# A change to a kernel

A Trainium2 kernel in raw Bass. Each change is traced through the code before it is run; then its result is given, and at the end why.

## The inputs

From the reference program:

~~~python
kernel_name = 'mk_adj_preln_d4_adj_256_5be0ea'
~~~

The reference program's inputs, by name, type and shape:

~~~text
x: float32 [4096, 256]
adj: int32 [4096, 4096]
L0_gnn_W: float32 [256, 256]
L0_gnn_a: float32 [4, 128]
L1_gnn_W: float32 [256, 256]
L1_gnn_a: float32 [512, 1]
L2_gnn_weights: float32 [4, 256, 64]
L2_gnn_biases: float32 [4, 64]
L2_gnn_phis: float32 [4, 128, 1]
L3_gnn_Wq: float32 [256, 256]
L3_gnn_bq: float32 [256]
L3_gnn_Wk: float32 [256, 256]
L3_gnn_bk: float32 [256]
L3_gnn_Wv: float32 [256, 256]
L3_gnn_bv: float32 [256]
~~~

## The kernel

This version passes the check below. Parts that the changes do not touch are left out, as marked.

~~~python
import concourse.bass as bass
from concourse import mybir
from contextlib import ExitStack
F32 = mybir.dt.float32
BF16 = mybir.dt.bfloat16
FP8 = mybir.dt.float8e4
I32 = mybir.dt.int32
I16 = mybir.dt.int16
ALU = mybir.AluOpType
ACT = mybir.ActivationFunctionType
AX = mybir.AxisListType.X
P = 128
N = 4096
D = 256
T = N // P
SLOTS = 24
KT = 9
# ... lines 18 to 35 left out
        self.ring = 5 if n == 3 else RING
        self.cols = 2 * D if n == 3 else D + heads
        self.row = D + heads + SLOTS // 2 if n == 1 else self.cols
        self.slot = max(self.row, D + 2 * heads)
LAYERS = [Layer(0, 4, 0.2, 1e30), Layer(1, 1, 0.01, 9e15), Layer(2, 4, 0.2, 1e9), Layer(3, 4, None, None)]
# ... lines 41 to 47 left out
        self.sem, self.n = sem, 0
# ... lines 49 to 75 left out
class Dense:
    def __init__(self, nc, ctx, own, io):
        self.io = io
        sem = lambda n: ctx.enter_context(nc.semaphore("g_" + n))
# ... lines 80 to 82 left out
        sb = lambda n, s, d=F32: own.enter_context(nc.sbuf_tensor("d_" + n, s, d))
        dr = lambda n, s: nc.dram_tensor("d_" + n, s, F32).ap()
# ... lines 85 to 145 left out
    def scalar(self, e):
# ... lines 147 to 152 left out
        for L in LAYERS:
# ... lines 154 to 157 left out
            with e.Fori(0, T) as i:
# ... lines 159 to 167 left out
                else:
                    H = L.heads
# ... lines 170 to 181 left out
            with e.Fori(0, T) as i:
# ... lines 183 to 195 left out
                for h in range(L.heads):
                    at = v0 + self.mask_steps(L) + hv * h
# ... lines 198 to 211 left out
    def vector(self, e):
        st, x, h, pr, y = self.st, self.x, self.h, self.pr, self.y
        c16, a16, mk, wx, bx, ab = self.c16, self.a16, self.mk, self.wx, self.bx, self.ab
        ps = self.ps
        ld, v0, a0, p0 = 0, 0, 0, 0
        for L in LAYERS:
# ... lines 218 to 239 left out
            with e.Fori(0, T) as i:
# ... lines 241 to 251 left out
                e.tensor_scalar(h[:], x[:], st[:, 6:7], st[:, 10:11], ALU.subtract, ALU.mult).then_inc(self.vec)
# ... lines 253 to 270 left out
            with e.Fori(0, T) as i:
                done = lambda n: e.wait_ge(self.vec, i * av + n)
                e.wait_ge(self.load, i * (16 * al) + 16 * (ld + first + self.head_loads(L)))
                if L.n == 3:
                    e.tensor_copy(c16[:], self.adj[:]).then_inc(self.vec)
                    for g in range(8):
                        e.wait_ge(self.mat, i * ap + (p0 + g + 1))
                        e.tensor_scalar(mk[:, 512 * g:512 * g + 512], ps[3 + g % 2][:], -1.0, 10000.0, ALU.add,
                                        ALU.mult).then_inc(self.vec)
                else:
# ... lines 281 to 286 left out
                    e.tensor_scalar(mk[:], mk[:], -1.0, L.big, ALU.add, ALU.mult).then_inc(self.vec)
                v = v0 + self.mask_steps(L)
                p = p0 + (8 if L.n == 3 else 0)
                for hh in range(H):
                    done(v)
                    if L.n == 3:
                        for g in range(8):
                            e.wait_ge(self.mat, i * ap + (p + g + 1))
                            e.scalar_tensor_tensor(c16[:, 512 * g:512 * g + 512], ps[5 + g % 2][:], 0.125,
                                                   mk[:, 512 * g:512 * g + 512], ALU.mult, ALU.add).then_inc(self.vec)
                        v, p = v + 8, p + 8
                    else:
# ... lines 299 to 301 left out
                        e.scalar_tensor_tensor(c16[:], c16[:], L.slope, c16[:], ALU.mult, ALU.max).then_inc(self.vec)
# ... lines 303 to 308 left out
                    e.tensor_scalar(st[:, 1:2], st[:, 0:1], -1.0, None, ALU.mult).then_inc(self.vec)
# ... lines 310 to 317 left out
                    e.tensor_scalar(y[:, hd * hh:hd * hh + hd], ps[2][:, 0:hd], st[:, 3:4], None,
                                    ALU.mult).then_inc(self.vec)
# ... lines 320 to 334 left out
    def tensor(self, e):
        ps, c16, a16 = self.ps, self.c16, self.a16
# ... lines 337 to 339 left out
        for L in LAYERS:
# ... lines 341 to 344 left out
            with e.Fori(0, T) as i:
# ... lines 346 to 357 left out
                if L.n == 3:
                    e.wait_ge(self.vec, i * nv + (v0 + 9))
                    for j in range(2):
                        for k in range(2):
                            at = D * j + P * k
# ... lines 363 to 367 left out
            with e.Fori(0, T) as i:
                if L.n == 3:
                    for g in range(8):
                        e.wait_ge(self.vec, i * av + (v0 + (1 if g < 2 else g)))
                        for k in range(4):
                            at = 512 * g + P * k
# ... lines 374 to 377 left out
                for h in range(H):
# ... lines 379 to 389 left out
                    for g in range(8):
                        e.wait_ge(self.vec, i * av + (v + 2 + max(0, g - 1)))
                        for k in range(4):
                            at = 512 * g + P * k
# ... lines 394 to 403 left out
class Sparse:
    def __init__(self, nc, ctx, io, ps):
        self.io, self.ps = io, ps
        sem = lambda n: ctx.enter_context(nc.semaphore("s_" + n))
        two = lambda n: [sem(n + "0"), sem(n + "1")]
        self.v = sem("v")
        self.vs = Steps(self.v)
        self.made, self.copied = sem("made"), sem("copied")
        self.adj_in, self.x_in = [sem(f"adj{n}") for n in range(4)], [sem(f"x{n}") for n in range(8)]
        self.w_in, self.w_ok, self.bs_in, self.bs_ok = sem("w_in"), sem("w_ok"), sem("bs_in"), sem("bs_ok")
        self.gw_in, self.squared, self.normsq, self.rooted_w = sem("gw_in"), sem("sq"), sem("nsq"), sem("rw")
        self.shifted_w, self.conv, self.keyed = sem("sw"), sem("conv"), sem("keyed")
        self.piled, self.worded, self.found = sem("piled"), sem("worded"), sem("found")
        self.lists, self.lists_out, self.ruled, self.offset = sem("lists"), sem("lists_out"), sem("ruled"), sem("off")
        self.voted, self.votes, self.flagged, self.flag = sem("voted"), sem("votes"), sem("flagged"), sem("flag")
        self.iotas, self.begun, self.signed, self.spanned = sem("iotas"), sem("begun"), sem("signed"), sem("spanned")
        self.split, self.rowed, self.taken, self.listed = sem("split"), sem("rowed"), sem("taken"), sem("listed")
        self.rel_t, self.irt_ok, self.seg_ok, self.seg_in = sem("rel_t"), sem("irt"), sem("seg_ok"), sem("seg_in")
# ... lines 422 to 429 stand in the diff
        self.lessened, self.weighed, self.apart, self.S_ok, self.agg = (sem(n) for n in ("less", "wei", "apart", "S", "agg"))
        self.evac, self.x_new, self.ex_in, self.ex_out = sem("evac"), sem("x_new"), sem("ex_in"), sem("ex_out")
        self.missed_ok, self.met_sum, self.sym_ok, self.sym = sem("missed"), sem("met"), sem("sym_ok"), sem("sym")
        self.summed, self.warmed = sem("summed"), sem("warmed")
        self.zed, self.own_in = sem("zed"), [sem(f"own{n}") for n in range(4)]
        self.out = sem("out")
        dr = lambda n, s, d=F32: nc.dram_tensor("s_" + n, s, d).ap()
# ... lines 437 to 443 stand in the diff
        self.count = sb("count", [P, P])
        self.xs = sb("xs", [P, T, D])
        self.ST = sb("ST", [P, T, EC], FP8)
        ji = sb("ji", [P, T * SLOTS])
# ... lines 448 to 454 left out
        self.sr = sb("sr", [P, 16])
        self.alone, self.first = sb("alone", [P, T]), sb("first", [P, T, KT])
# ... lines 457 to 468 stand in the diff
            self.wx, self.bx = s2("wx", [P, 2, 3 * D + 8]), s2("bx", [1, 3 * D + 8])
            self.tb = s2("tb", [P, 4 * 268])
            self.tbt = self.tb[:].rearrange("p (j n) -> p j n", j=4)
            self.hb = s2("hb", [P, 2, D])
            self.hT = s2("hT", [P, 2, 2, P])
            with ExitStack() as own:
                s2 = lambda n, s, d=F32: sb(n, s, d, own)
                self.adj = s2("adj", [P, 4, 8, 512], I32)
                self.a8 = s2("a8", [P, 2, 8, 512], FP8)
                self.bits_f, self.bits_i = s2("bits_f", [P, 8]), s2("bits_i", [P, 8], I32)
                self.bits = s2("bits", [P, 9], BF16)
                self.wrow_f, self.wrow = s2("wrow_f", [1, T, 9]), s2("wrow", [1, 9 * T], BF16)
                self.keys, self.piles = s2("keys", [P, 2, 4, 256]), s2("piles", [P, 2, 4, T])
                self.w24 = s2("w24", [P, 4, SLOTS])
                self.wi, self.wf, self.base = s2("wi", [P, 96], I32), s2("wf", [P, 96]), s2("base", [P, 96])
# ... lines 484 to 488 left out
            with ExitStack() as own:
                s2 = lambda n, s, d=F32: sb(n, s, d, own)
                s2("under", [P, 6 * KT * LAYERS[0].slot])
                self.rh = [s2("rh0", [P, T, 26], BF16), s2("rh1", [P, T, 26], BF16)]
                self.kk, self.jv = s2("kk", [P, 4 * KT]), s2("jv", [P, 4 * KT])
                self.eix, self.i24 = s2("eix", [P, KT]), s2("i24", [P, SLOTS])
                u = s2("u", [P, 2 * EC + T * 26 + 4 * KT * SLOTS])
# ... lines 496 to 498 left out
                self.eq = u[:, 2 * EC + T * 26:2 * EC + T * 26 + 4 * KT * SLOTS].rearrange("p (c s) -> p c s", c=4 * KT)
                self.segb, self.seg = u[0:T, 0:FW // 2].bitcast(BF16), u[0:T, EC:EC + FW]
                self.irt = u[0:T, 2 * EC + T * 26 + 4 * KT * SLOTS - EC:]
        with ExitStack() as own:
# ... lines 503 to 509 stand in the diff
            self.sx = s2("sx", [P, 2 * KT * 8])
            self.rc = s2("rc", [P, 2, 8])
            self.own, self.hit, self.missed = s2("own", [P, 2, 20]), s2("hit", [P, 20]), s2("missed", [P, 20])
    def bank(self, b, a=0, n=512):
        return self.ps[:, 512 * b + a:512 * b + a + n]
    def rows(self, L, t, n=1):
# ... lines 516 to 521 stand in the diff
        return (2 * n, 2 * n + 1) if n < 15 else (n + 15,)
    def group(self, t):
        return t // 2 if t < 30 else t - 15
    def units(self, l, m):
        return m if l == 0 else 17 * l - 1 + m
# ... lines 527 to 530 left out
    def pcols(self, L, n=1):
# ... lines 532 to 539 left out
    def out_bank(self, L, t):
        H = L.heads
# ... lines 542 to 551 left out
    def sp_dma(self, e, out, src, sem):
        e.dma_start(out, src, allow_slow_non_contiguous=True).then_inc(sem, 16)
# ... lines 554 to 588 left out
    def sp_d0(self, e, L, n):
# ... lines 590 to 593 left out
        self.sp_dma(e, self.d0[0:HS * c * H, G % 2, :], wide(src, 1, H), self.d0_in[G % 2])
    def sp_own(self, e, L, t):
# ... lines 596 to 601 left out
        self.sp_dma(e, self.mine[:, t % 4, :], self.tab_d[L.n][P * t:P * t + P, a:a + D], self.own_in[t % 4])
    def sp_q_load(self, e, t):
# ... lines 604 to 615 stand in the diff
        self.sp_dma(e, self.io["out"].rearrange("(t p) d -> p t d", p=P)[:, t[0]:t[-1] + 1, :],
                    self.xs[:, t[0]:t[-1] + 1, :], self.out)
    def sp_layer(self, e, L, lo, hi):
        if lo == 0:
            self.sp_d0(e, L, 0)
            if L.n < 3:
                e.wait_ge(self.projected, T * (L.n + 1))
                self.sp_weights(e, LAYERS[L.n + 1])
            if L.n == 2:
                e.wait_ge(self.sym_ok, 1)
                self.sp_dma(e, self.sym_d, self.sym_i(), self.sym)
            if L.n == 2:
                e.wait_ge(self.bs_ok, 1)
                self.sp_dma(e, self.bs[1:2, :], self.bias_part(1), self.bs_in)
# ... lines 630 to 695 left out
    def gp_gather(self, e, L, t):
        gb, s = self.rows(L, t), t % L.ring
# ... lines 698 to 701 left out
        if t >= L.ring:
            e.wait_ge(self.agg, T * L.n + t - L.ring + 1)
# ... lines 704 to 706 left out
    def gp_layer(self, e, L, lo, hi):
        if lo == 0:
# ... lines 709 to 712 left out
            for t in range(L.ring):
                if L.n == 3 and t == 1:
                    e.wait_ge(self.q_proj, T)
                    e.wait_ge(self.zed, 17)
# ... lines 717 to 719 left out
    def act_look(self, e):
        e.wait_ge(self.made, 3)
        e.activation(self.onesb[:], self.ones[0:3, :], ACT.Copy).then_inc(self.copied)
        e.wait_ge(self.shifted_w, 1)
        e.activation(self.bits[:, 0:8], self.bits_i[:].bitcast(F32), ACT.Copy).then_inc(self.copied)
        e.activation(self.bits[:, 8:9], self.ones[:, 0:1], ACT.Copy).then_inc(self.copied)
        e.wait_ge(self.made, 9)
        e.activation(self.wrow[:], self.wrow_f[:].rearrange("p r w -> p (r w)"), ACT.Copy).then_inc(self.copied)
        for q in range(32):
# ... lines 729 to 732 left out
            e.activation(self.a8[:, q % 2], self.adj[:, r], ACT.Copy, saturate=False).then_inc(self.conv)
# ... lines 734 to 746 left out
            if q == 19:
# ... lines 748 to 751 left out
                e.activation(w[0:1, 0, :], self.bank(5)[0:1, :], ACT.Sqrt, scale=256.0).then_inc(self.rooted_w)
# ... lines 753 to 755 left out
    def act_keys(self, e, s):
# ... lines 757 to 760 left out
        e.activation(self.keys[:, s % 2].rearrange("p j (r w) -> p j r w", w=8), words[:, :, :, 0:8],
                     ACT.Copy).then_inc(self.keyed)
        e.activation(self.piles[:, s % 2], words[:, :, :, 8], ACT.Copy).then_inc(self.keyed)
    def act_hidden4(self, e, m):
# ... lines 765 to 767 left out
        for j in range(2):
            t = 2 * m + j
            e.activation(self.hb[:, j, :], self.xs[:, t, :], ACT.Relu, bias=st[:, 44 + t % 4:45 + t % 4],
                         scale=st[:, 40 + t % 4:41 + t % 4]).then_inc(self.hidden)
# ... lines 772 to 784 left out
    def act_hidden(self, e, l, m):
        st = self.stat
        e.wait_ge(self.normed, self.norms(l, m) + 1)
        if l == 1:
            if m >= 2:
                old = self.group(self.tiles(m)[0] - 4)
                e.wait_ge(self.tab_out[old % 2], self.stored(1, old))
                e.wait_ge(self.si_ok, self.units(1, m - 1))
        else:
            e.wait_ge(self.turned, self.units(l, m))
        for t in self.tiles(m):
            j = t % 2
            h = self.tbt[:, t % 4, 0:D] if l == 1 else self.hb[:, j, :]
            e.activation(h, self.xs[:, t, :], ACT.Relu, bias=st[:, 22 + j:23 + j],
                         scale=st[:, 20 + j:21 + j]).then_inc(self.hidden)
    def act_turned(self, e, l, m):
        t = (2 * m, 2 * m + 1) if l == 0 else self.tiles(m)
        a, b = t[0] % 2, t[-1] % 2 + 1
        e.wait_ge(self.turned, self.units(l, m) + 1)
        e.wait_ge(self.projected, T * l + t[0])
        if l == 3:
            e.wait_ge(self.q_proj, t[0])
        e.activation(self.hT[:, a:b].rearrange("p j k m -> p (j k m)"), self.bank(6, D * a, D * (b - a)),
                     ACT.Copy).then_inc(self.hT_ok)
# ... lines 809 to 811 left out
    def act_row(self, e, l, m, t):
        L = LAYERS[l]
        H = L.heads
        cols = D + 2 * H
        tiles = (2 * m, 2 * m + 1) if l == 0 else self.tiles(m)
        e.wait_ge(self.projected, T * l + t + 1)
        if l == 3:
            kv = self.tb[:, 512 * (t % 2):512 * (t % 2) + 512]
            if t >= 2:
                e.wait_ge(self.tab_out[t % 2], self.stored(3, t - 2))
                e.wait_ge(self.zed, self.group(t - 2) + 1)
# ... lines 823 to 825 left out
            e.activation(kv, self.bank(7), ACT.Copy).then_inc(self.tabbed)
# ... lines 827 to 830 left out
        if t == tiles[0] and m >= 2:
# ... lines 832 to 834 left out
            e.wait_ge(self.si_ok, self.units(l, m - 1))
        if l == 1:
            e.activation(self.hw(m)[:, t % 2, :], self.bank(7, 0, D), ACT.Copy)
            e.activation(self.tbt[:, t % 4, D:cols], self.bank(7, D, 2 * H), ACT.Copy).then_inc(self.tabbed)
        else:
            e.activation(self.tbt[:, t % 4, 0:cols], self.bank(7, 0, cols), ACT.Copy).then_inc(self.tabbed)
        if t == tiles[-1]:
            e.wait_ge(self.tabbed, T * l + t + 1)
            a = tiles[0] % 4
# ... lines 844 to 863 stand in the diff
    def act_distance(self, e, L, t):
        g = T * L.n + t
        if g == 0:
            e.wait_ge(self.listed, 8)
        if g >= 2:
            e.wait_ge(self.agg, g - 1)
        for U in range(3 * g, 3 * g + 3):
            for i in range(3):
                k = 3 * (U % 3) + i
                m = e.activation(self.s_part(U)[:, i, :], self.count[:], ACT.Square, bias=self.irel[:, t, k:k + 1], scale=-1.0)
            m.then_inc(self.apart)
    def act_equal(self, e, L, t):
        g = T * L.n + t
        for U in range(3 * g, 3 * g + 3):
            e.wait_ge(self.apart, U + 1)
            e.activation(self.s_part(U), self.s_part(U), ACT.Relu, bias=self.ones[:, 0:1], scale=-4.0).then_inc(self.S_ok)
    def act_exp(self, e, L, n):
        H, G, tiles = L.heads, 17 * L.n + n, self.tiles(n)
# ... lines 882 to 887 left out
        both = self.sc[:, G % 2, :, 0:KT * H * len(tiles)].rearrange("p b (k t h) -> p k t b h", k=KT, h=H)
# ... lines 889 to 892 left out
    def act_scale(self, e, L, t):
        g, j, H = T * L.n + t, t % 2, L.heads
        before = T * max(L.n - 1, 0) + t - 1
# ... lines 896 to 899 left out
        if L.n == 3:
            mine = self.mine[:, t % 4, :]
            for h in range(H):
                hd = slice(L.hd * h, L.hd * h + L.hd)
                e.activation(mine[:, hd], mine[:, hd], ACT.Copy, scale=self.rc[:, j, 4 + h:5 + h])
        for h in range(H):
            m = e.activation(y[:, L.hd * h:L.hd * h + L.hd], ov[:, L.hd * h:L.hd * h + L.hd], ACT.Copy,
                             scale=self.rc[:, j, h:h + 1])
        m.then_inc(self.evac)
        if L.n == 0:
            em = self.em[:, j, :]
            e.wait_ge(self.evac, g + 1)
            e.activation(em, y, ACT.Relu, scale=-1.0).then_inc(self.ex_in)
            e.wait_ge(self.ex_in, t + 1)
# ... lines 914 to 921 stand in the diff
                self.act_last_step(e, n)
            elif n < 15:
                self.act_step(e, L, n)
            else:
                self.act_end(e, L, n)
    def act_step(self, e, L, n):
# ... lines 928 to 935 stand in the diff
        if n:
            self.act_turned(e, l, n - 1)
        self.act_equal(e, L, t + 2)
        if scale:
# ... lines 940 to 942 left out
        self.act_exp(e, L, n + 1)
        self.act_root(e, l, n)
# ... lines 945 to 957 stand in the diff
            self.act_turned(e, l, 14)
            self.act_row(e, l, 14, 28)
            self.act_exp(e, L, 16)
# ... lines 961 to 967 stand in the diff
            self.act_scale(e, L, 31)
        self.act_rows(e, l, 15)
        self.act_root(e, l, 16)
        self.act_hidden(e, l, 16)
        self.act_turned(e, l, 16)
# ... lines 973 to 980 stand in the diff
            self.act_onehot(e, L, 30)
            self.act_exp(e, L, 15)
# ... lines 983 to 985 left out
            self.act_scale(e, L, 29)
            return
# ... lines 988 to 996 stand in the diff
        wx, bx, tmp, vs, H = self.wx, self.bx, self.tmp, self.vs, L.heads
        e.wait_ge(self.w_in, 16 * sum(LOADS[0:L.n + 1]))
        if L.n == 3:
# ... lines 1000 to 1002 left out
            e.tensor_tensor(b, b, self.bs[0:1, :], ALU.subtract).then_inc(self.v)
# ... lines 1004 to 1006 left out
            e.tensor_tensor(b, b, self.bias_part(1), ALU.subtract).then_inc(self.v)
# ... lines 1008 to 1012 left out
        for s in (1, 0):
            dst = D + (H if s == 0 else 0)
            e.tensor_tensor(prod, wx[:, :, 0:D], wide(ab[:, s, :], 1, 2), ALU.mult).then_inc(self.v)
# ... lines 1016 to 1019 left out
            if L.n == 2:
                e.tensor_tensor(prod[0:1, 0, :], bx[0:1, 0:D], ab[0:1, s, :], ALU.mult).then_inc(self.v)
# ... lines 1022 to 1042 left out
    def vec_norm(self, e, l, m):
# ... lines 1044 to 1050 left out
        e.scalar_tensor_tensor(st[:, 22 + a:22 + b], mv[:, a:b, 0], -1.0, st[:, 20 + a:20 + b], ALU.mult,
                               ALU.mult).then_inc(self.normed)
    def vec_split(self, e, src, r, si, last):
# ... lines 1054 to 1056 left out
        e.tensor_tensor(r, src, si[0], ALU.subtract).then_inc(self.v)
# ... lines 1058 to 1060 left out
        e.tensor_tensor(si[2], r, si[1], ALU.subtract).then_inc(last)
    def vec_si(self, e, l, m):
        L, vs = LAYERS[l], self.vs
        tiles = (2 * m, 2 * m + 1) if l == 0 else self.tiles(m)
        H, a, c, t0 = L.heads, tiles[0] % 4, len(tiles), tiles[0]
        tb = self.tbt[:, a:a + c, :]
        z = tb[:, :, D + 2 * H:D + 3 * H]
        r = self.sr[:, 0:2 * c * H].rearrange("p (j h) -> p j h", j=c)
        e.wait_ge(self.tabbed, T * l + tiles[-1] + 1)
        e.tensor_tensor(z, tb[:, :, D:D + H], tb[:, :, D + H:D + 2 * H], ALU.add).then_inc(self.v)
        e.wait_ge(self.v, vs.up())
        e.scalar_tensor_tensor(z, z, L.slope, z, ALU.mult, ALU.max).then_inc(self.v)
        e.wait_ge(self.v, vs.up())
        if l == 1:
            x = self.xs[:, t0:t0 + c, :]
            e.tensor_tensor(x, x, self.hw(m)[:, t0 % 2:t0 % 2 + c], ALU.add)
        self.vec_split(e, tb[:, :, D + H:D + 3 * H], r, [self.si3[:, t0:t0 + c, n, 0:2 * H] for n in range(3)], self.si_ok)
    def vec_z(self, e, m):
        vs, t = self.vs, self.tiles(m)
        a, c, t0 = t[0] % 2, len(t), t[0]
        prod = self.tmp[:, 1, :].rearrange("p (j d) -> p j d", j=2)[:, 0:c]
        k = self.tb[:, 0:1024].rearrange("p (j n) -> p j n", j=2)[:, a:a + c, 0:D]
# ... lines 1083 to 1088 stand in the diff
        e.tensor_reduce(z, prod.rearrange("p j (h d) -> p j h d", h=4), AX, ALU.add).then_inc(self.v)
        e.wait_ge(self.v, vs.up())
# ... lines 1091 to 1109 stand in the diff
        e.wait_ge(self.v, self.vs.up())
        e.tensor_scalar(self.bits_i[:], self.bits_i[:], 23, None, ALU.logical_shift_left).then_inc(self.shifted_w)
        self.vec_weights(e, LAYERS[0])
        for s in range(9):
            if s < 8:
                self.vec_norm4(e, s)
            if s:
                self.vec_words(e, s - 1)
                self.vec_si(e, 0, 2 * s - 2)
                self.vec_decode(e, s - 1)
                if s < 8:
                    self.vec_si(e, 0, 2 * s - 1)
# ... lines 1122 to 1126 left out
    def vec_norm4(self, e, s):
# ... lines 1128 to 1143 left out
        e.scalar_tensor_tensor(st[:, 44:48], mv[:, :, 0], -1.0, st[:, 40:44], ALU.mult, ALU.mult).then_inc(self.normed)
    def vec_largest(self, e, to, values):
        vs, at = self.vs, [0] * 4
        for step in range(5):
            for j in range(4):
                if step:
                    e.wait_ge(self.v, at[j])
# ... lines 1151 to 1161 left out
    def vec_decode(self, e, s):
# ... lines 1163 to 1174 left out
        e.tensor_scalar(base, wf, 16.0, -134.0, ALU.mult, ALU.add).then_inc(self.v)
        vs.up()
        e.tensor_tensor(rest, K, wf, ALU.subtract).then_inc(self.v)
        e.wait_ge(self.v, vs.up())
        for i in range(DEEP):
# ... lines 1180 to 1182 left out
            if i < DEEP - 1:
                e.tensor_tensor(rest3, rest3, top[:, :, i, :], ALU.subtract).then_inc(self.v)
# ... lines 1185 to 1189 left out
        e.scalar_tensor_tensor(self.cand[:].rearrange("p j c -> p (j c)"), all_(exp[:]), 0.0, all_(top[:]), ALU.is_gt,
                               ALU.mult).then_inc(self.v)
        e.wait_ge(self.v, vs.up())
    def vec_pick(self, e, s):
# ... lines 1194 to 1201 left out
        e.tensor_tensor(flat, lst, wide(sm[:, 0, of], 2, SLOTS), ALU.is_equal).then_inc(self.v)
# ... lines 1203 to 1205 left out
    def vec_bound(self, e):
# ... lines 1207 to 1209 left out
        e.scalar_tensor_tensor(b, b, -1.0, b, ALU.mult, ALU.max).then_inc(self.v)
# ... lines 1211 to 1213 left out
        e.tensor_tensor(b[:, 0:D], b[:, 0:D], b[:, D:2 * D], ALU.mult).then_inc(self.v)
# ... lines 1215 to 1221 left out
    def vec_decide(self, e):
# ... lines 1223 to 1227 left out
        e.tensor_scalar(sm[:, 4, :], self.bank(0, T, T), float(EC + P), None, ALU.is_le).then_inc(self.v)
        vs.up()
        e.tensor_scalar(sm[:, 5, :], self.bank(0, 0, T), sm[:, 0, 0:1], 1.0, ALU.subtract, ALU.add).then_inc(self.v)
# ... lines 1231 to 1248 left out
    def vec_prepare(self, e):
# ... lines 1250 to 1252 left out
        e.tensor_scalar(sm[:, 7, :], sm[:, 5, :], -1.0, 0.5, ALU.mult, ALU.add).then_inc(self.begun)
# ... lines 1254 to 1256 left out
        e.tensor_tensor(some, lst, wide(sm[:, 0, :], 2, SLOTS), ALU.is_gt).then_inc(self.v)
        e.wait_ge(self.v, vs.up())
        e.tensor_tensor(some, some, lst, ALU.mult).then_inc(self.v)
        e.wait_ge(self.v, vs.up())
        e.tensor_tensor(some[:, :, 0:SLOTS - 1], some[:, :, 0:SLOTS - 1], lst[:, :, 1:SLOTS], ALU.max).then_inc(self.v)
# ... lines 1262 to 1267 left out
        e.tensor_tensor(rh[1][:], rl, rh[0][:], ALU.subtract).then_inc(self.split)
        for t in range(4):
            self.vec_span(e, t)
    def vec_edges(self, e):
# ... lines 1272 to 1274 left out
        for g in range(8):
# ... lines 1276 to 1282 left out
            e.tensor_tensor(kk4, wide(self.eix[:], 1, 4), B[:, :, :, 24], ALU.subtract).then_inc(self.v)
# ... lines 1284 to 1309 left out
    def vec_scores(self, e, L, n):
        vs, H, G, tiles = self.vs, L.heads, 17 * L.n + n, self.tiles(n)
# ... lines 1312 to 1314 left out
        both = self.sx[:, 0:KT * c * w]
# ... lines 1316 to 1326 left out
        if L.n < 3:
# ... lines 1328 to 1332 left out
            e.scalar_tensor_tensor(flat, flat, L.slope, flat, ALU.mult, ALU.max).then_inc(self.v)
# ... lines 1334 to 1344 left out
    def vec_dots(self, e, t):
        L, n = LAYERS[3], self.group(t)
# ... lines 1347 to 1350 left out
        e.wait_ge(self.gat[t % L.ring], self.landed(L, t))
        for c in range(6):
            x = 5 * t + c
            part = lambda x: self.tmp[:, x % 3, :].rearrange("p (k d) -> p k d", k=2)[:, 0:2 if x % 5 < 4 else 1]
            if c < 5:
                e.wait_ge(self.q_exp, x + 1)
                if x >= 3:
                    e.wait_ge(self.dotted, x - 2)
                e.tensor_tensor(part(x), self.bank((0, 6, 7)[x % 3]).rearrange("p (k d) -> p k d", k=2)[:, 0:2 if c < 4 else 1],
                                g4[:, 0, 2 * c:min(2 * c + 2, KT), 0:D], ALU.mult).then_inc(self.q_mul)
            if c:
                e.wait_ge(self.q_mul, x)
# ... lines 1363 to 1386 left out
    def vec_mutual(self, e, n):
        vs, L, tiles = self.vs, LAYERS[1], self.tiles(n)
# ... lines 1389 to 1391 left out
        met = self.met[:, 0:KT * c * SLOTS].rearrange("p (c s) -> p c s", s=SLOTS)
        irel = self.irel[:, t0:t0 + c, :].rearrange("p t k -> p (t k)")
        own, hit = self.own[:, 1, 0:KT * c], self.hit[:, 0:KT * c]
        e.wait_ge(self.iotas, 5)
        e.scalar_tensor_tensor(own, irel, float(P * t0), self.own[:, 0, 0:KT * c], ALU.add, ALU.add).then_inc(self.v)
        e.wait_ge(self.v, vs.up())
        e.wait_ge(self.lists_out, 16)
        e.tensor_tensor(met, theirs, wide(own, 2, SLOTS), ALU.is_equal).then_inc(self.v)
        e.wait_ge(self.v, vs.up())
        e.tensor_reduce(hit, met, AX, ALU.add).then_inc(self.v)
        e.wait_ge(self.v, vs.up())
        e.scalar_tensor_tensor(hit, hit, -1.0, irel, ALU.add, ALU.mult).then_inc(self.v)
# ... lines 1404 to 1408 left out
    def vec_symmetric(self, e):
# ... lines 1410 to 1412 left out
        e.tensor_scalar(self.sym_i(), self.bank(2, 0, 1)[0:1, :], 0.0, None, ALU.is_equal).then_inc(self.sym_ok)
    def vec_weigh(self, e, L, t, u):
# ... lines 1415 to 1420 left out
        e.tensor_tensor(vv[:, k], vv[:, k], wide(p[:, k, :], 3, L.hd), ALU.mult).then_inc(self.weighed)
    def vec_finish(self, e, L, t):
# ... lines 1423 to 1428 left out
        e.wait_ge(self.agg, g + 1)
# ... lines 1430 to 1434 left out
        if not apart:
            e.tensor_tensor(by_head(mine), by_head(mine), wide(q, 2, L.hd), ALU.mult).then_inc(self.v)
# ... lines 1437 to 1440 left out
        if L.n == 1:
            e.scalar_tensor_tensor(x, ov, rc, x, ALU.mult, ALU.add).then_inc(self.v)
            vs.up()
            e.tensor_tensor(q, q, rc, ALU.mult).then_inc(self.v)
            e.wait_ge(self.v, vs.up())
            e.scalar_tensor_tensor(x, mine, q, x, ALU.mult, ALU.add).then_inc(self.evac)
            e.wait_ge(self.evac, g + 1)
            return
        if L.n == 3:
            e.tensor_tensor(q, q, rc, ALU.mult).then_inc(self.summed)
# ... lines 1451 to 1470 left out
    def vec_spread(self, e, L, n, norm=-1):
# ... lines 1472 to 1476 left out
    def vec_layer(self, e, L, lo, hi):
# ... lines 1478 to 1501 left out
                self.vec_last_step(e, n)
        if L.n == 3:
# ... lines 1504 to 1515 stand in the diff
            self.vec_shift(e, L, n + 1)
            if L.n == 1:
# ... lines 1518 to 1520 left out
        if n < 16:
            self.vec_less(e, L, n + 1)
# ... lines 1523 to 1538 stand in the diff
        self.vec_dots(e, 2 * n + 3)
        self.vec_scores(e, L, n + 1)
# ... lines 1541 to 1547 left out
    def vec_last_end(self, e):
        L = LAYERS[3]
# ... lines 1550 to 1567 left out
    def pe_look(self, e):
# ... lines 1569 to 1596 left out
        e.matmul(self.bank(0, T, T), self.ones[:], self.deg[:], start=True, stop=True).then_inc(self.offset)
# ... lines 1598 to 1620 left out
    def pe_hidden(self, e, l, m):
        tiles = (2 * m, 2 * m + 1) if l == 0 else self.tiles(m)
        e.wait_ge(self.hidden, T * l + tiles[-1] + 1)
        e.wait_ge(self.hT_ok, self.units(l, m))
# ... lines 1625 to 1632 left out
    def pe_project_tile(self, e, l, m, t):
        cols = D + 2 * LAYERS[l].heads
        e.wait_ge(self.hT_ok, self.units(l, m) + 1)
# ... lines 1636 to 1643 left out
        o = self.bank(7, 0, b - a)
# ... lines 1645 to 1647 left out
            x = e.matmul(o, self.ones[0:1, :], self.bx[0:1, a:b], start=False, stop=True)
        if l == 3:
# ... lines 1650 to 1656 stand in the diff
            for k in range(2):
                e.matmul(o, self.hT[:, j, k, :], self.wx[:, k, 0:D], start=(k == 0), stop=False)
            e.matmul(o, self.onesb[:], self.bs[:, 0:D], start=False, stop=True).then_inc(self.q_proj)
    def pe_expand(self, e, L, n):
        H, tiles = L.heads, self.tiles(n)
        e.wait_ge(self.si_ok, min(n, 15) + 1 if L.n == 0 else self.units(L.n, n) + 1)
        sx, w = self.expansion(L, n), H if L.n == 3 else 2 * H
        for j, t in enumerate(tiles):
            for k in range(KT):
                m = e.matmul(sx[:, k * len(tiles) + j], self.ST[:, t, P * k:P * k + P], self.si3[:, t, :, 0:w],
                             start=True, stop=True)
        m.then_inc(self.expanded)
    def pe_expand_q(self, e, x):
# ... lines 1670 to 1682 stand in the diff
        pc = self.ps[0:rows, 1024:1024 + HE]
        twice = self.sc2[:, 0:HC * rows].rearrange("p (k n) -> p k n", k=HC)
# ... lines 1685 to 1690 left out
    def pe_turn_back(self, e, L, n):
        G, rows = 17 * L.n + n, HS * len(self.tiles(n)) * L.heads
        pt, F = self.bank(2, 0, HC * rows), self.F[0:rows, :]
# ... lines 1694 to 1697 left out
    def pe_add(self, e, L, U):
        t, u, S = U // 3 % T, U % 3, self.s_part(U)
# ... lines 1700 to 1708 left out
        for i in range(3):
            k = 3 * u + i
            m = e.matmul(o, S[:, i, :], g4[:, 0, k, lo:lo + D + 2 * L.heads], start=(k == 0), stop=(k == KT - 1))
        if u == 2:
            m.then_inc(self.agg)
    def pe_layer(self, e, L, lo, hi):
        if lo == 0:
            if L.n == 2:
                e.wait_ge(self.missed_ok, 1)
                e.matmul(self.bank(2, 0, 1)[0:1, :], self.missed[:, 17:18], self.ones[:, 0:1], start=True,
                         stop=True).then_inc(self.met_sum)
# ... lines 1720 to 1726 stand in the diff
            self.pe_turn(e, L, 0)
            self.pe_turn_back(e, L, 0)
# ... lines 1729 to 1742 left out
    def pe_warm(self, e, l, m, n):
        e.wait_ge(self.hT_ok, self.units(l, m))
# ... lines 1745 to 1774 left out
    def pe_tile(self, e, L, t):
        U = 3 * (T * L.n + t)
# ... lines 1777 to 1797 left out
def program(nc, x, adj, W0, a0, W1, a1, weights, biases, phis, Wq, bq, Wk, bk, Wv, bv, out):
    io = dict(x=x, adj=adj, W0=W0, a0=a0, W1=W1, a1=a1, weights=weights, biases=biases, phis=phis,
              Wq=Wq, bq=bq, Wk=Wk, bk=bk, Wv=Wv, bv=bv, out=out)
    with ExitStack() as ctx:
        ps = ctx.enter_context(nc.psum_tensor("ps", [P, 4096], F32))
# ... lines 1803 to 1809 left out
        def chosen(e, sem, flag):
            e.wait_ge(sem, 16)
# ... lines 1812 to 1840 left out
        def _(e):
            s.act_look(e)
            s.act_signs(e, 0, 4)
            with e.If(chosen(e, s.flag, s.flag_d)):
                s.act_signs(e, 4, T)
                for L in LAYERS[0:3]:
                    s.act_layer(e, L, 0, 17)
                with e.If(chosen(e, s.sym, s.sym_d)):
                    s.act_layer(e, L3, 0, 17)
# ... lines 1850 to 1856 stand in the diff
                    general.scalar(e)
            with e.Else():
# ... lines 1859 to 1866 left out
        def _(e):
            s.vec_look(e)
            s.vec_prepare(e)
            with e.If(chosen(e, s.flag, s.flag_d)):
                s.vec_edges(e)
                for L in LAYERS[0:3]:
                    s.vec_layer(e, L, 0, 17)
# ... lines 1874 to 1880 stand in the diff
            with e.Else():
                e.wait_ge(s.spanned, 4)
# ... lines 1883 to 1887 left out
        def _(e):
            s.pe_look(e)
            with e.If(chosen(e, s.flag, s.flag_d)):
                s.pe_edges(e)
                for L in LAYERS[0:3]:
# ... lines 1893 to 1895 left out
                with e.Else():
                    e.wait_ge(s.q_proj, T)
# ... lines 1898 to 1921 left out
~~~

## The check

Each version is built for the chip and then run in the instruction-level simulator with its race detector on. The run must end, and the outputs must be finite and agree with the reference within bounds. A version can fail by a data race, a semaphore race, a deadlock, NaN or inf, wrong values, a read of memory that it has not written, or a refusal by the build. The simulator fills memory that was never written with NaN and refuses most reads of bytes that still belong to an earlier tile.

## Change 1, to the kernel above

~~~diff
--- before.py
+++ after.py
@@ -422,8 +422,8 @@
         self.var_ok, self.rooted, self.normed = sem("var"), sem("rooted"), sem("normed")
         self.hidden, self.turned, self.hT_ok = sem("hidden"), sem("turned"), sem("hT")
         self.projected, self.tabbed, self.tab_out, self.si_ok = sem("proj"), sem("tabbed"), two("tab"), sem("si")
-        self.q_proj, self.q0_ok, self.r_ok, self.q1_ok = sem("q_proj"), sem("q0"), sem("r"), sem("q1")
-        self.q2_ok, self.q_st, self.q_in, self.q_exp, self.q_mul = sem("q2"), sem("q_st"), two("q_in"), sem("qe"), sem("qm")
+        self.q_proj, self.q_ok, self.unfolded = sem("q_proj"), sem("q"), sem("unfolded")
+        self.q_st, self.q_in, self.q_exp, self.q_mul = sem("q_st"), two("q_in"), sem("qe"), sem("qm")
         self.gat, self.d0_in = [sem(f"gat{n}") for n in range(8)], two("d0")
         self.expanded, self.raw_ok, self.dotted = sem("expanded"), sem("raw"), sem("dotted")
         self.turned_raw, self.shifted, self.back, self.p_ok = sem("traw"), sem("shifted"), sem("back"), sem("p")
@@ -437,7 +437,7 @@
         self.flag_d, self.sym_d = dr("flag", [1, 1], I32), dr("sym", [1, 1], I32)
         self.seg_d = dr("segments", [T // 2, 2 * HS, HW], BF16)
         self.tab_d = [dr(f"tab{L.n}", [N, L.row]) for L in LAYERS]
-        self.q_d = dr("q", [N, 3 * D], BF16)
+        self.q_d = dr("q", [N, D])
         def sb(n, s, d=F32, c=ctx):
             return c.enter_context(nc.sbuf_tensor("s_" + n, s, d))
         self.ident, self.ones = sb("ident", [P, P]), sb("ones", [P, P])
@@ -457,12 +457,11 @@
         self.mine = sb("mine", [P, 4, D])
         self.flag_t = sb("flag_t", [1, 1], I32)
         self.tmp = sb("tmp", [P, 3, 512])
-        self.qs = sb("qs", [P, 2, 3 * D], BF16)
-        self.qr = self.tmp[:, 0, :].rearrange("p (j d) -> p j d", j=2)
+        early = sb("early", [P, 3 * D])
+        self.q = early[:, 0:2 * D].rearrange("p (j d) -> p j d", j=2)
         self.em = self.tmp[:, 0, :].rearrange("p (j d) -> p j d", j=2)
-        early = self.qs[:].rearrange("p b n -> p (b n)").bitcast(F32)
         self.lst16 = early[:, 0:T * SLOTS // 2]
-        self.met = self.qs[:].rearrange("p b n -> p (b n)")[:, 0:20 * SLOTS]
+        self.met = early[:, 0:10 * SLOTS].bitcast(BF16)
         self.small = early[:, 480:736].rearrange("p (s t) -> p s t", s=8)
         with ExitStack() as tables:
             s2 = lambda n, s, d=F32: sb(n, s, d, tables)
@@ -503,7 +502,7 @@
             s2 = lambda n, s, d=F32: sb(n, s, d, own)
             self.gb = s2("gb", [P, LOW + RING * KT * max(L.slot for L in LAYERS[0:3])])
             self.y = s2("y", [P, 2, D])
-            self.S = s2("S", [P, 2, KT, P])
+            self.S, self.rows_of = s2("S", [P, 2, KT, P]), s2("rows_of", [P, 13 * P])
             self.F = s2("F", [32, HE])
             self.d0 = s2("d0", [32, 2, HW], BF16)
             self.sc, self.sc2 = s2("sc", [P, 2, 2, (KT + 1) * 8]), s2("sc2", [P, HC * HS * 8])
@@ -516,6 +515,13 @@
         size = KT * L.slot
         at = (t + 4) % L.ring * size if L.n == 3 else LOW + t % L.ring * size
         return self.gb[:, at:at + n * size].rearrange("p (t k w) -> p t k w", t=n, k=KT)
+    def unfolding(self, t, a, b):
+        if t % 2 == 0:
+            return self.rows_of[:, P * a:P * b]
+        if b <= 5:
+            at = LAYERS[3].ring * KT * LAYERS[3].slot
+            return self.gb[:, at + P * a:at + P * b]
+        return self.rows_of[:, P * (a + 4):P * (b + 4)]
     def landed(self, L, t):
         return 16 * KT * ((12 + t // L.ring if L.n == 3 else 4 * L.n + t // 8) + 1)
     def tiles(self, n):
@@ -604,12 +610,12 @@
         e.wait_ge(self.q_st, 16 * 17 if t < 2 else 16 * (self.group(t) + 1))
         if t >= 2:
             e.wait_ge(self.q_exp, 5 * (t - 1))
-        self.sp_dma(e, self.qs[:, t % 2, :], self.q_d[P * t:P * t + P, :], self.q_in[t % 2])
+        self.sp_dma(e, self.q[:, t % 2, :], self.q_d[P * t:P * t + P, :], self.q_in[t % 2])
     def sp_q_store(self, e, m):
         t = self.tiles(m)
-        e.wait_ge(self.q2_ok, m + 1)
+        e.wait_ge(self.q_ok, m + 1)
         self.sp_dma(e, self.q_d.rearrange("(t p) d -> p t d", p=P)[:, t[0]:t[-1] + 1, :],
-                    self.qs[:, t[0] % 2:t[-1] % 2 + 1, :], self.q_st)
+                    self.q[:, t[0] % 2:t[-1] % 2 + 1, :], self.q_st)
     def sp_out(self, e, n):
         t = self.tiles(n)
         e.wait_ge(self.x_new, 64 + t[-1] + 1)
@@ -844,20 +850,23 @@
             e.dma_start(self.tab_d[l].rearrange("(t p) d -> p t d", p=P)[:, tiles[0]:t + 1, 0:D + H],
                         self.tbt[:, a:a + len(tiles), 0:D + H],
                         allow_slow_non_contiguous=True).then_inc(self.tab_out[m % 2], 16)
-    def act_q0(self, e, m):
+    def act_q(self, e, m):
         t = self.tiles(m)
         a, b = t[0] % 2, t[-1] % 2 + 1
         e.wait_ge(self.q_proj, t[-1] + 1 if m < 15 else T)
         e.wait_ge(self.q_st, 16 * m)
-        e.activation(self.qs[:, a:b, 0:D], self.bank(0, D * a, D * (b - a)).rearrange("p (j d) -> p j d", d=D), ACT.Copy,
-                     scale=0.125).then_inc(self.q0_ok)
+        e.activation(self.q[:, a:b], self.bank(0, D * a, D * (b - a)).rearrange("p (j d) -> p j d", d=D), ACT.Copy,
+                     scale=0.125).then_inc(self.q_ok)
     def hw(self, m):
         return self.tmp[:, 1 + m % 2, :].rearrange("p (j d) -> p j d", j=2)
-    def act_q1(self, e, m):
-        t = self.tiles(m)
-        a, b = t[0] % 2, t[-1] % 2 + 1
-        e.wait_ge(self.r_ok, m + 1)
-        e.activation(self.qs[:, a:b, D:2 * D], self.qr[:, a:b], ACT.Copy).then_inc(self.q1_ok)
+    def act_unfold(self, e, t):
+        if t >= 2:
+            e.wait_ge(self.q_exp, 5 * (t - 1))
+        if t == 1:
+            e.wait_ge(self.agg, 3 * T)
+        for a, b in ((0, 5), (5, KT)) if t % 2 else ((0, KT),):
+            m = e.activation(self.unfolding(t, a, b), self.ST[:, t, P * a:P * b], ACT.Copy)
+        m.then_inc(self.unfolded)
     def act_onehot(self, e, L, t):
         self.act_distance(e, L, t)
         self.act_equal(e, L, t)
@@ -914,8 +923,14 @@
             e.activation(em, em, ACT.Exp, scale=-1.0).then_inc(self.ex_out)
     def act_layer(self, e, L, lo, hi):
         if lo == 0:
+            if L.n == 3:
+                self.act_unfold(e, 0)
+                self.act_unfold(e, 1)
             self.act_onehot(e, L, 0)
             self.act_onehot(e, L, 1)
+            if L.n == 3:
+                self.act_unfold(e, 2)
+                self.act_unfold(e, 3)
             self.act_exp(e, L, 0)
         for n in range(lo, hi):
             if L.n == 3:
@@ -928,8 +943,6 @@
         l, t, scale = L.n + 1, 2 * n, L.n != 1
         if n:
             self.act_hidden(e, l, n - 1)
-            if L.n == 2 and n > 1:
-                self.act_q1(e, n - 2)
         self.act_distance(e, L, t + 2)
         if scale:
             self.act_scale(e, L, t)
@@ -945,13 +958,11 @@
         if n:
             self.act_row(e, l, n - 1, t - 1)
             if L.n == 2:
-                self.act_q0(e, n - 1)
+                self.act_q(e, n - 1)
         self.act_onehot(e, L, t + 3)
     def act_end(self, e, L, n):
         l, scale = L.n + 1, L.n != 1
         self.act_hidden(e, l, n - 1)
-        if L.n == 2:
-            self.act_q1(e, n - 2)
         if n == 15:
             if scale:
                 self.act_scale(e, L, 30)
@@ -961,7 +972,7 @@
             self.act_root(e, l, 15)
             self.act_row(e, l, 14, 29)
             if L.n == 2:
-                self.act_q0(e, 14)
+                self.act_q(e, 14)
             return
         self.act_turned(e, l, 15)
         if scale:
@@ -973,8 +984,7 @@
         self.act_rows(e, l, 16)
         if L.n == 2:
             for m in (15, 16):
-                self.act_q0(e, m)
-                self.act_q1(e, m)
+                self.act_q(e, m)
     def act_last_step(self, e, n):
         L = LAYERS[3]
         if n == 14:
@@ -988,9 +998,11 @@
         if n >= 15:
             self.act_scale(e, L, n + 15)
             return
+        self.act_unfold(e, 2 * n + 4)
         self.act_onehot(e, L, 2 * n + 2)
         self.act_scale(e, L, 2 * n)
         self.act_scale(e, L, 2 * n + 1)
+        self.act_unfold(e, 2 * n + 5)
         self.act_onehot(e, L, 2 * n + 3)
         self.act_exp(e, L, n + 1)
     def vec_weights(self, e, L):
@@ -1083,6 +1095,7 @@
         z, r = (self.sr[:, 8 * n:8 * n + 4 * c].rearrange("p (j h) -> p j h", j=c) for n in range(2))
         if m == 0:
             e.wait_ge(self.bs_in, 32)
+        e.wait_ge(self.q_ok, m + 1)
         e.wait_ge(self.tabbed, 3 * T + t[-1] + 1)
         e.tensor_tensor(prod, self.bank(0, D * a, D * c).rearrange("p (j d) -> p j d", d=D), k, ALU.mult).then_inc(self.zed)
         e.wait_ge(self.zed, m + 1)
@@ -1091,19 +1104,6 @@
         e.tensor_scalar(z, z, 0.125, None, ALU.mult).then_inc(self.v)
         e.wait_ge(self.v, vs.up())
         self.vec_split(e, z, r, [self.si3[:, t0:t0 + c, n, 0:4] for n in range(3)], self.si_ok)
-    def vec_r(self, e, m):
-        t = self.tiles(m)
-        a, b = t[0] % 2, t[-1] % 2 + 1
-        e.wait_ge(self.q0_ok, m + 1)
-        self.vec_z(e, m)
-        e.scalar_tensor_tensor(self.qr[:, a:b], self.bank(0, D * a, D * (b - a)).rearrange("p (j d) -> p j d", d=D), 0.125,
-                               self.qs[:, a:b, 0:D], ALU.mult, ALU.subtract).then_inc(self.r_ok)
-    def vec_q2(self, e, m):
-        t = self.tiles(m)
-        a, b = t[0] % 2, t[-1] % 2 + 1
-        e.wait_ge(self.q1_ok, m + 1)
-        e.tensor_tensor(self.qs[:, a:b, 2 * D:3 * D], self.qr[:, a:b], self.qs[:, a:b, D:2 * D],
-                        ALU.subtract).then_inc(self.q2_ok)
     def vec_look(self, e):
         e.wait_ge(self.made, 8)
         e.tensor_copy(self.bits_i[:], self.bits_f[:]).then_inc(self.v)
@@ -1504,12 +1504,11 @@
             self.vec_last_end(e)
     def vec_step(self, e, L, n):
         l, t = L.n + 1, self.tiles(n)
-        own = self.vec_q2 if L.n == 2 else lambda e, m: self.vec_si(e, l, m)
         self.vec_spread(e, L, n, n - 1)
         if n < 16:
             self.vec_scores(e, L, n + 1)
         if n > 1 and L.n == 2:
-            self.vec_r(e, n - 2)
+            self.vec_z(e, n - 2)
         for j in t:
             self.vec_finish(e, L, j)
         if n < 16:
@@ -1523,16 +1522,15 @@
         for j in t[1:]:
             self.vec_settle(e, L, j)
             self.vec_stats(e, j)
-        if n in range(2, 16):
-            own(e, n - 2)
+        if n in range(2, 16) and L.n < 2:
+            self.vec_si(e, l, n - 2)
         self.vec_var(e, l, n)
         if n == 16:
             self.vec_norm(e, l, 16)
-            own(e, 14)
-            for m in (15, 16):
-                if L.n == 2:
-                    self.vec_r(e, m)
-                own(e, m)
+            for m in (15, 16) if L.n == 2 else ():
+                self.vec_z(e, m)
+            for m in (14, 15, 16) if L.n < 2 else ():
+                self.vec_si(e, l, m)
     def vec_last_step(self, e, n):
         L = LAYERS[3]
         self.vec_spread(e, L, n)
@@ -1650,7 +1648,7 @@
             x = e.matmul(o, self.onesb[:], self.bs[:, a:b], start=False, stop=True)
         x.then_inc(self.projected)
     def pe_q(self, e, m):
-        e.wait_ge(self.r_ok, min(m, 15))
+        e.wait_ge(self.zed, min(m, 15))
         for t in self.tiles(m):
             j = t % 2
             o = self.bank(0, D * j, D)
@@ -1670,13 +1668,13 @@
         t, c = x // 5, x % 5
         if c == 0:
             e.wait_ge(self.q_in[t % 2], 16 * (t // 2 + 1))
+            e.wait_ge(self.unfolded, t + 1)
         if x >= 3:
             e.wait_ge(self.q_mul, x - 2)
         for i in range(2 if c < 4 else 1):
-            for s in range(3):
-                k = 2 * c + i
-                m = e.matmul(self.bank((0, 6, 7)[x % 3], D * i, D), self.ST[:, t, P * k:P * k + P],
-                             self.qs[:, t % 2, D * s:D * s + D], start=(s == 0), stop=(s == 2))
+            k = 2 * c + i
+            m = e.matmul(self.bank((0, 6, 7)[x % 3], D * i, D), self.unfolding(t, k, k + 1),
+                         self.q[:, t % 2, :], start=True, stop=True)
         m.then_inc(self.q_exp)
     def pe_turn(self, e, L, n):
         G, rows = 17 * L.n + n, HS * len(self.tiles(n)) * L.heads
@@ -1720,7 +1718,7 @@
                 e.wait_ge(self.sym_ok, 1)
             if L.n == 3:
                 e.wait_ge(self.tabbed, 4 * T)
-                e.wait_ge(self.r_ok, 17)
+                e.wait_ge(self.zed, 17)
                 for x in range(13):
                     self.pe_expand_q(e, x)
             self.pe_expand(e, L, 0)
@@ -1850,7 +1848,7 @@
                 with e.Else():
                     for t in (30, 31):
                         e.wait_ge(s.tab_out[t % 2], s.stored(3, t))
-                    e.wait_ge(s.q1_ok, 17)
+                    e.wait_ge(s.q_ok, 17)
                     e.wait_ge(s.q_st, 16 * 17)
                     e.nop().then_inc(halt)
                     e.wait_ge(halt, 4)
@@ -1874,7 +1872,7 @@
                 with e.If(chosen(e, s.sym, s.sym_d)):
                     s.vec_layer(e, L3, 0, 17)
                 with e.Else():
-                    e.wait_ge(s.q2_ok, 17)
+                    e.wait_ge(s.si_ok, s.units(3, 16) + 1)
                     e.nop().then_inc(halt)
                     e.wait_ge(halt, 4)
                     general.vector(e)
~~~

### Trace

1. The hunks in order:
   - Semaphores: `q0_ok`, `r_ok`, `q1_ok`, `q2_ok` give way to `q_ok` and `unfolded`.
   - `q_d` becomes fp32 `[N, D]`. `qs` becomes `early`, with views `q`, `lst16`, `met`, `small`; `qr` goes.
   - `rows_of` `[P, 13 * P]` is added, and `unfolding` also uses the tail of `gb`.
   - `sp_q_load` and `sp_q_store` move `q`.
   - `act_q` replaces `act_q0`/`act_q1`, and `act_unfold` is new. `act_layer`, `act_step`, `act_end` and `act_last_step` follow.
   - `vec_z` gains a wait; `vec_r` and `vec_q2` go; `vec_step` is rearranged.
   - `pe_q` and `pe_layer` wait on `zed`. `pe_expand_q` does one fp32 matmul per k and waits on `unfolded`. The two Else waits change.

2. The `early` overlay. The old `qs` held 1536 bf16, or 768 words, and `early` holds 768 words. `q` is words 0..511. `met` is 240 words read as 480 bf16; the largest slice is 9*2*24 = 432. `small` is 480..735 and overlaps `q`, but old `qs` slot 1 covered it too. `met` is used in layer 1 and `act_q` runs in layer 2, behind `q_proj`. This closes.

3. Does `unfolding` leave `gb`? For layer 3, ring 5 and slot 512 give `at` = 5*9*512 = 23040, and five blocks end at 23680. Layer 1 has row 256+1+12 = 269, so the widest slot is 269. `gat` has eight entries and `landed` divides by 8, so RING is 8 and `gb` is LOW + 8*9*269 = LOW + 19368. LOW's definition is left out. The tables it must clear are 1552+776+1072+512+512 = 4424 words, which gives 23792. On that basis five blocks fit and a sixth would not. Odd t, k=5..8 use `rows_of` blocks 9..12; even t use 0..8. They are disjoint, and 13 blocks are allocated.

4. Space. `rows_of` adds 6656 bytes per partition. Several persistent allocations are left out, so no total can be formed.

5. Does the tail of `gb` still belong to layer 2? Slot 7 of layer 2 is 4424+7*2376 = 21056..23431, which overlaps 23040..23679. The first write there is `act_unfold(1)`, behind `e.wait_ge(self.agg, 3 * T)`, which is 96, the last layer 2 tile. Layer 3 gathers stop at 23040. This closes.

6. Reuse of the unfolded rows. `act_unfold(t)` waits `q_exp` >= 5*(t-1). For t=2 that is 5, and x=0..4 are tile 0, so its reads are over. For t=31 it is 150, the end of tile 29. PE waits `unfolded` >= t+1 at c=0. Each tile increments once, on the last activation. The 5+4 split for odd t stays in order on ACT's FIFO, though a reader relies on the last increment covering the earlier activation of the same engine.

7. Could this cycle? At the start PE issues x=0..12; x=10 needs `unfolded` 3. ACT reaches `act_unfold(2)` after two one-hots and needs `q_exp` 5, which needs only tile 0. `act_unfold(3)` needs 10, and x=9 needs `q_mul` 7 from `vec_dots`. At step n, `act_unfold(2n+4)` needs `q_exp` 10n+15. If PE adds five x per tile, tile 2n takes it from 13+10n to 18+10n, and those lie in tiles up to 2n+3, already unfolded. Tile 2n+1 reaches 2n+4, unfolded at the start of the step. At n=13 the indices are 30 and 31; n=14 returns earlier. The placement of the PE calls is left out, but the counts agree with the opening 13.

8. The matmul. The lhsT is fp32 `unfolding`, 128 columns; the rhs is fp32 `q[:, t % 2, :]`, 256 columns; the output is half a bank. `start=True, stop=True` means the second half's start clears bits, but nothing accumulates in the first half. A one-hot row times fp32 replaces the three bf16 parts, so values hold.

9. `q` slots. The store of m waits `q_ok` m+1. `act_q(m)` waits `q_st` 16*m, so earlier stores have left. Loads for t<2 wait 16*17. Later ones wait `q_exp` 5*(t-1), after PE has read the slot.

10. Bank 0 during layer 2. `vec_z(m)` now waits `q_ok` m+1 before its product increments `zed`. `pe_q(m)` waits `zed` min(m,15), so both readers of group m-1 are done for m<=15. For m=16 the write is tile 31, in the other half, but the bank is the same. `act_q(15)` and `vec_z(15)` both follow `q_proj` T, so no PE write meets them. Layer 3's x=0 follows `zed` 17, which implies `q_ok` 17.

11. Reader against reader. The Trainium skill's PSUM page says ScalarE and VectorE reads of one bank and quadrant at the same time collide, even on disjoint columns. Formerly ACT ran q0(15), then q1(15) with its wait on `r_ok` 16, then q0(16). Now it runs `act_q(15)`, `act_q(16)`. `vec_z(15)` starts on `q_ok` 16 and reads columns 0..255. `act_q(16)` waits `q_proj` T and `q_st` 256 and reads 256..511. No semaphore links them.

12. How close do they come? `q_st` 256 needs the group 15 store, issued only after `q_ok` 16. The DMA page gives about 2 us fixed cost. Vector has already passed `vec_norm` 16, which `act_hidden` 16 needs, so it normally stands waiting at `q_ok` 16; 256 to 300 elements take well under 1 us. The reads do not overlap in time, and two reads are no data race. Only a check demanding order between readers would object.

13. The `si_ok` and Else waits. `units(3,16)` + 1 = 50+16+1 = 67. Layer 0 gives 16 increments and three layers of 17 give 51, together 67. `q_ok` reaches 17. Neither hangs. For L.n < 2 the order 14, 15, 16 of `vec_si` is unchanged.

14. Forecast. The riskiest new memory access, `act_unfold(1)` into `gb`, is closed by the wait on `agg` 96. What remains is the unordered pair of bank 0 reads at groups 15 and 16, kept apart only by a DMA's latency, and an unseen space total. A pass is more likely, with a bank conflict as the main alternative.

Verdict before the run: it passes the check (chance of passing: 66 in 100).

### Result

The version failed with a data race.

~~~text
PsumBankConflict: PSUM bank conflict (core 0): Activation READ(ps) and the earlier DVE READ(ps) both use PSUM bank 0, partitions 0-31, and nothing orders them: the earlier instruction is DVE instruction #3088 and engine Activation is only synchronized with DVE instructions through #3087.
Prior Instruction I-16331 : DVE TensorTensor wait:S[s_tabbed]>=127 out=[dt.float32@s_tmp_set+512:[[1536, 128], [1, 256]]] in=[dt.float32@ps_set:[[4096, 128], [1, 256]], dt.float32@s_tb_set:[[1072, 128], [1, 256]]] op=AluOpType.mult  update:S[s_zed]++1
Current Instruction I-8201 : ACT Activation wait:S[s_q_st]>=256 out=[dt.float32@s_early_set+256:[[768, 128], [1, 256]]] in=[dt.float32@ps_set+256:[[4096, 128], [1, 256]], 0, 0.125, 0] func=ActivationFunctionType.Copy  update:S[s_q]++1
Prior Instruction Traceback:
  File 
~~~

## Trying a fix

Step 11 found it. The DVE side, `s_tabbed`>=127 = 3*32+31, is `vec_z(15)`; the Activation side, `s_q_st`>=256 at `ps`+256, is `act_q(16)`. Removing `r_ok` left them unordered. `act_q(m)` must follow group m-1's product, signalled by `zed` m.

~~~diff
--- before.py
+++ after.py
@@ -855,4 +855,5 @@
         a, b = t[0] % 2, t[-1] % 2 + 1
         e.wait_ge(self.q_proj, t[-1] + 1 if m < 15 else T)
+        e.wait_ge(self.zed, m)
         e.wait_ge(self.q_st, 16 * m)
         e.activation(self.q[:, a:b], self.bank(0, D * a, D * (b - a)).rearrange("p (j d) -> p j d", d=D), ACT.Copy,
~~~

`act_q(16)` now follows `zed` 16, the product of `vec_z(15)`, which needs only `q_ok` 16 and rows tabbed earlier, so no cycle forms. For m up to 15 `pe_q(m)` already implies the wait. `vec_z(16)` still follows `q_ok` 17. The remaining risk is a fault in layer 3 that this one hid, perhaps in the unfolded rows or the unseen PE interleaving; the counts read there make a pass likely. Chance of passing: 80 in 100.

The patched version passed the check.

The run confirms that the wait on `zed` closes the bank 0 pair, and the check met no further fault behind it; the patched version was not run on a chip. This is a cure: it adds a missing edge for `m == 16`, while for smaller `m` it repeats order that `pe_q` already gives.

## Why change 1 failed

The check's message names two reads of bank 0 that nothing orders, and the Trainium skill's PSUM page gives the rule behind it: simultaneous ScalarE and VectorE reads of one bank and quadrant raise an error and mostly return wrong data, even on disjoint columns. Before the change, `act_q1(15)` stood ahead of `act_q0(16)`, and DVE answered its wait only after both of its bank reads. The store's latency likely keeps the reads apart on a chip, but nothing guarantees it; not run.

The trace in hindsight. Step 11 found the pair and correctly wrote "No semaphore links them." Step 12 then dismissed it with "two reads are no data race" and a latency estimate. The check reports this PSUM bank conflict as a data race, and the page cited in step 11 counts reads against reads. About 2 us of DMA time is no ordering edge, yet step 14 ranked this certain gap below a pass.

The printed waits pointed to the gap. `q_st` 256 descends from `q_ok` 16, `q_proj` T descends from `zed` 15, and neither descends from `zed` 16. The place of `sp_q_store` in its queue is left out, and the message settles that no path runs through it.

Step 10 covered PE writes against both readers correctly; its order for `m <= 15` holds, and so the wait in the patched version adds order at `m == 16` alone.

To carry over. When a removed stage carried a wait between engines, check that any two accesses by different engines to the same PSUM bank and quadrant, reads on ScalarE and VectorE included, are still ordered by semaphores, in one direction or the other. A wait for a DMA that was released by the same event as the other engine's access does not order them.
